# A change to a kernel

A Trainium2 kernel in raw Bass for eight cores. Each change is traced through the code before it is run; then its result is given, and at the end why.

## The inputs

From the reference program:

~~~python
kernel_name = 'mk_macaron_d1_jaxref_r4_82e7c3'
_drawn_inputs = setup_inputs
def setup_inputs(seed: int=0):
    np.random.seed(seed)
    _w = jnp.asarray
    def _L0_attn_setup():
        import jax, jax.numpy as jnp
        import numpy as np
        B, L, E, H = (1, 1024, 256, 16)
        D = E // H
        EPS = 1e-06
        key = jax.random.key(seed)
        k1, k2, k3 = jax.random.split(key, 3)
        x = jax.random.normal(k1, (B, L, E), dtype=jnp.float32)
        qkv_w = jax.random.normal(k2, (E, 3 * E), dtype=jnp.float32) / np.sqrt(E)
        qkv_b = jnp.zeros((3 * E,), dtype=jnp.float32)
        out_w = jax.random.normal(k3, (E, E), dtype=jnp.float32) / np.sqrt(E)
        out_b = jnp.zeros((E,), dtype=jnp.float32)
        return {'x': x, 'qkv_w': qkv_w, 'qkv_b': qkv_b, 'out_w': out_w, 'out_b': out_b}
    _L0_attn_in = _L0_attn_setup()
    def _L0_ffn_setup():
        import jax, jax.numpy as jnp
        import numpy as np
        DIM = 256
        HIDDEN = 768
        SCALE = 1.0 / 127.0
        def _dequant(w_int, dtype):
            return w_int.astype(dtype) * jnp.asarray(SCALE, dtype)
        key = jax.random.key(seed)
        k_x, k_g, k_u, k_d = jax.random.split(key, 4)
        x = jax.random.normal(k_x, (4, 512, DIM), dtype=jnp.float32)
        w_gate = jax.random.randint(k_g, (HIDDEN, DIM), -127, 128, dtype=jnp.int32)
        w_up = jax.random.randint(k_u, (HIDDEN, DIM), -127, 128, dtype=jnp.int32)
        w_down = jax.random.randint(k_d, (DIM, HIDDEN), -127, 128, dtype=jnp.int32)
        return {'x': x, 'w_gate': w_gate, 'w_up': w_up, 'w_down': w_down}
    _L0_ffn_in = _L0_ffn_setup()
    _d = {'L0_attn_x': _L0_attn_in['x'], 'L0_attn_qkv_w': _L0_attn_in['qkv_w'], 'L0_attn_qkv_b': _L0_attn_in['qkv_b'], 'L0_attn_out_w': _L0_attn_in['out_w'], 'L0_attn_out_b': _L0_attn_in['out_b'], 'L0_ffn_w_gate': _L0_ffn_in['w_gate'], 'L0_ffn_w_up': _L0_ffn_in['w_up'], 'L0_ffn_w_down': _L0_ffn_in['w_down']}
    _x0 = _d['L0_attn_x']
    _d['L0_attn_x'] = jax.random.normal(jax.random.fold_in(jax.random.key(seed), 1), (8, 1024, 256), dtype=_x0.dtype)
    del _x0
    return _d
def setup_inputs(seed=0):
    import zlib
    import numpy as np
    out = dict(_drawn_inputs(seed))
    spreads = {'L0_attn_qkv_b': (0.0, 2.0), 'L0_attn_out_b': (0.0, 2.0)}
    factors = {'L0_attn_qkv_w': 24.792, 'L0_attn_out_w': 8.0}
    for name, (base, spread) in spreads.items():
        noise = np.random.default_rng([zlib.crc32(name.encode()), seed]).standard_normal(out[name].shape)
        drawn = base * np.exp(spread * noise) if base else spread * noise
        out[name] = jnp.asarray(drawn.astype(out[name].dtype))
    for name, factor in factors.items():
        out[name] = (out[name] * factor).astype(out[name].dtype)
    return out
~~~

## The kernel

This version passes the check below. Parts that the changes do not touch are left out, as marked.

~~~python
from contextlib import ExitStack
import concourse.bass as bass
from concourse import mybir
FP32 = mybir.dt.float32
FP16 = mybir.dt.float16
I32 = mybir.dt.int32
ALU = mybir.AluOpType
ACT = mybir.ActivationFunctionType
AX = mybir.AxisListType
CORES = 8
P = 128
L, E, H = 1024, 256, 16
D = E // H
F = 768
HALF = L // 2
T = HALF // P
PAIR = 2 * P
SUB = P // 2
GROUP = 32
KE = E // P
KF = F // P
# ... lines 22 to 28 left out
LIMITS = ((128.0, 0.0), (128.0, 0.0), (128.0, 0.0), (16.0, 2.0 ** -6), (16.0, 2.0 ** -6), (4096.0, 0.0))
NL = len(LIMITS)
GATE, UP = 0, 1
# ... lines 32 to 43 stand in the diff
N_LN = 6
N_GU = 2 * NS
N_DN = 8
N_CH = 2 * T
N_SUB = 2 * N_CH
N_PROJ = 8
N_VP = 4
def build(nc, x, w_gate, w_up, w_down, w_qkv, b_cols, b_v, w_out, b_out, out):
    x_t = x.rearrange("(h t p) e -> h p t e", h=2, p=P)
    out_t = out.rearrange("(h t p) e -> h p t e", h=2, p=P)
    with ExitStack() as ctx:
        def sb(name, shape, dt=FP32):
            return ctx.enter_context(nc.sbuf_tensor(name, shape, dt))
        def sem(name):
            return ctx.enter_context(nc.semaphore(name))
        ps = ctx.enter_context(nc.psum_tensor("ps", [P, 8, 512], FP32))
# ... lines 60 to 66 left out
        bqk_up = sb("bqk_up", [P, 4])
        bv = sb("bv", [P, E])
        bo = sb("bo", [P, E])
        ident = sb("ident", [P, P])
# ... lines 71 to 82 left out
        ones = sb("ones", [P, HALF])
# ... lines 84 to 98 left out
        within = sb("within", [1, 2 * NL])
        use_split = sb("use_split", [1, 1], I32)
        spare_act = sb("spare_act", [P, 1])
# ... lines 102 to 108 stand in the diff
        mean2 = sb("mean2", [P, T])
        gap = sb("gap", [P, T])
        gap2 = sb("gap2", [P, T])
# ... lines 112 to 115 left out
        silu = sb("silu", [P, 2, HALF])
        hT = sb("hT", [P, 2, KF, HALF])
        h32 = sb("h32", [P, 2, HALF])
# ... lines 119 to 131 stand in the diff
        no_state = sb("no_state", [P, GROUP])
        den = sb("den", [P, T, GROUP])
        den_tok = sb("den_tok", [P, T, GROUP])
        rden_tok = sb("rden_tok", [P, T, H])
# ... lines 136 to 141 stand in the diff
        oT16 = oT[:, :, :].bitcast(FP16).rearrange("p k (s n) -> p k s n", s=2)
        gate_up_loaded = [[sem(f"w_{name}_loaded_{i}") for i in range(2)] for name in ("gate", "up")]
        w_down_loaded = sem("w_down_loaded")
# ... lines 145 to 150 left out
        consts_ready = sem("consts_ready")
# ... lines 152 to 168 left out
        xn_ready = sem("xn_ready")
# ... lines 170 to 174 left out
        silu_done = sem("silu_done")
        h_done = sem("h_done")
# ... lines 177 to 179 left out
        res_done = sem("res_done")
        xb_done = sem("xb_done")
        proj_done = sem("proj_done")
        relu_done = sem("relu_done")
        min_done = sem("min_done")
        elu_done = sem("elu_done")
        kq_done = sem("kq_done")
        vp_done = sem("vp_done")
        v_done = sem("v_done")
        kt_done = sem("kt_done")
        ktok_done = sem("ktok_done")
        qz_done = sem("qz_done")
        kcum_done = sem("kcum_done")
        z_done = sem("z_done")
        den_done = sem("den_done")
        den_copied = sem("den_copied")
        rden_ready = sem("rden_ready")
        s_done = sem("s_done")
        masked = sem("masked")
# ... lines 199 to 212 left out
        res2_done = sem("res2_done")
# ... lines 214 to 221 left out
        def v_pair(keys, t, f, g):
            return v_tok[keys, t, f * 8 + 2 * g:f * 8 + 2 * g + 2, 0:D]
        def v_padded(keys, t, h):
            flat = v_tok[keys, t].rearrange("p h d -> p (h d)")
            at = 2 * D * h - D * (h % 2)
            return flat[:, at:at + 2 * D]
# ... lines 228 to 263 left out
        def _(pool):
            nc.gpsimd.memset(zeros16[:, :], 0.0).then_inc(zeros_ready, 1)
            nc.gpsimd.memset(minus_half[:, :], -0.5)
# ... lines 267 to 289 stand in the diff
                        s = n % NS
                        pool.wait_ge(h_hi_done, b * N_GU + (n + 1))
                        nc.gpsimd.tensor_tensor(hT16[:, s // KF, s % KF, 1, :], h32[:, n % 2, :],
                                                hT16[:, s // KF, s % KF, 0, :], ALU.subtract).then_inc(h_lo_done, 1)
            def lo_of_o(split, b, n):
                if split:
                    tok = slice(n % T * P, n % T * P + P)
                    pool.wait_ge(o_hi_done, b * N_CH + (n + 1))
                    nc.gpsimd.tensor_tensor(oT16[:, :, 1, tok], o32[:, :, tok], oT16[:, :, 0, tok],
                                            ALU.subtract).then_inc(o_lo_done, 1)
            def program(split, b):
                ln = b * N_LN
                pow_rstd(ln + 1)
                lo_of_h(split, b, (0,))
# ... lines 304 to 326 stand in the diff
                lo_of_h(split, b, range(18, 2 * NS - 1))
            program(True, 0)
            again_unless_within(pool, program)
        @block.scalar
        def _(act):
            def float16_of(j, i):
# ... lines 333 to 335 left out
                nc.scalar.activation(w16[:, :, cols], w[:, :, cols].bitcast(I32), ACT.Copy).then_inc(ready, 1)
# ... lines 337 to 340 left out
            def copy_xt(split, h, at):
                for i in range(2):
                    tok = slice(i * PAIR, i * PAIR + PAIR)
                    dst = xT16[:, h, :, 0, tok] if split else xT[:, h, :, tok]
                    act.wait_ge(xt_done, 2 * (at - 1) + i + 1)
                    nc.scalar.activation(dst, ps[:, XT_BANK[(at - 1) % N_LN] + i, :].rearrange("p (k n) -> p k n", k=KE),
                                         ACT.Copy).then_inc(xt_copied, 1)
            def gate(split, b, steps):
                for n in steps:
                    s = n % NS
                    act.wait_ge(gate_done, b * N_GU + (n + 1))
                    act.wait_ge(h_done, b * N_GU + (n - 1 + 2))
                    nc.scalar.activation(silu[:, n % 2, :], ps[:, GATE, :], ACT.Silu,
                                         scale=W_SCALE / XN_UP).then_inc(silu_done, 1)
                    if split:
# ... lines 356 to 365 stand in the diff
                        nc.scalar.activation(elu_m[:, 0, :], src, ACT.Relu, bias=minus_bqk[:, j:j + 1],
                                             scale=-c_att).then_inc(relu_done, 1)
                    else:
                        act.wait_ge(min_done, b * 4 + (2 * h + j // 2 + 1))
                    nc.scalar.activation(elu_r[:, j % 2, :], src, ACT.Relu, bias=bqk[:, j:j + 1], scale=c_att)
                    if j % 2 == 0:
# ... lines 372 to 386 stand in the diff
                if h:
                    act.wait_ge(state_done, b * 2 + h)
                for a in range(2):
                    for v in range(2):
                        last = nc.scalar.activation(
# ... lines 392 to 394 left out
                last.then_inc(kv_done, 1)
            def copy_den(b, h):
                act.wait_ge(den_done, b * 2 + (h + 1))
                nc.scalar.activation(den[:, :, :], ps[:, DEN, 0:P].rearrange("p (c i) -> p c i", i=GROUP), ACT.Identity,
                                     bias=den_eps[:, 0:1]).then_inc(den_copied, 1)
            def repeat_rden(b, h):
                act.wait_ge(rtok_done, b * 2 + (h + 1))
                nc.scalar.activation(rden_rep[:, :, :],
                                     rden_tok[:, :, :].rearrange("p c h -> p (c h)").unsqueeze(2).broadcast_to([P, T * H, D]),
                                     ACT.Copy).then_inc(rrep_done, 1)
            def copy_rden(split, b, h):
# ... lines 406 to 412 stand in the diff
                    tok = slice(n % T * P, n % T * P + P)
                    act.wait_ge(o_done, b * N_CH + (n + 1))
                    nc.scalar.activation(oT16[:, :, 0, tok], o32[:, :, tok], ACT.Copy).then_inc(o_hi_done, 1)
            def load_table(func):
                nc.scalar.activation(spare_act[:, 0:1], zero[:, 0:1], func)
            def program(split, b):
# ... lines 419 to 422 left out
                gate(split, b, (0, 1, 2))
                if split:
                    hi_of_attention_weights()
                gate(split, b, (3,))
# ... lines 427 to 447 stand in the diff
                copy_den(b, 1)
                repeat_rden(b, 1)
# ... lines 450 to 468 left out
        def _(dve):
# ... lines 470 to 494 left out
            def ln_apply(src, at):
                dve.wait_ge(rstd_ready, at)
                if at > 1:
                    dve.wait_ge(xt_done, 2 * (at - 1))
                for t in range(T):
                    last = nc.vector.tensor_scalar(xn[:, t, :], src[:, t, :], mean[:, t:t + 1],
                                                   rstd[:, t:t + 1], ALU.subtract, ALU.mult)
                    if t % 2:
                        last.then_inc(xn_ready, 1)
# ... lines 504 to 520 left out
            def last_lo_of_h(split, b, n):
                if split:
                    s = n % NS
                    dve.wait_ge(h_hi_done, b * N_GU + (n + 1))
                    dve.wait_ge(h_lo_done, b * N_GU + (n + 2))
                    nc.vector.tensor_tensor(hT16[:, s // KF, s % KF, 1, :], h32[:, n % 2, :],
                                            hT16[:, s // KF, s % KF, 0, :], ALU.subtract).then_inc(h_lo_done, 1)
            def residual(split, b, ffn, h):
                for i in range(2):
                    src = (xr if ffn else xin)[:, h, 2 * i:2 * i + 2, :]
                    dve.wait_ge(dn_done, b * N_DN + (4 * ffn + 2 * h + i + 1))
                    nc.vector.scalar_tensor_tensor(out=xr[:, h, 2 * i:2 * i + 2, :],
                                                   in0=ps[:, DOWN + i, :].rearrange("p (t e) -> p t e", t=2),
                                                   scalar=0.5 * W_SCALE / (H_UP if split else 1.0), in1=src,
# ... lines 535 to 544 stand in the diff
                c_att = 1.0 / (XN_UP * (W_UP if split else 1.0))
# ... lines 546 to 552 stand in the diff
                last.then_inc(v_done, 1)
            def scan(b, h):
                for f in range(KE):
# ... lines 556 to 569 stand in the diff
                if h:
                    first = kv[:, :, :, :, 0:1].rearrange("p f v e m -> p (f v e) m")
# ... lines 572 to 574 left out
                nc.vector.tensor_tensor_scan(state[:, h].rearrange("p f x m -> p (f x m)"),
                                             resume[:, :, :].rearrange("p x m -> p (x m)"),
                                             kv[:, :, :, :, :].rearrange("p f v e m -> p (f v e m)"),
                                             0.0, ALU.mult, ALU.add).then_inc(state_done, 1)
# ... lines 579 to 584 left out
            def normalise(split, b, n):
                tok = slice(n % T * P, n % T * P + P)
                dve.wait_ge(rden_ready, b * 4 + (n // 2 + 1))
                dve.wait_ge(pv_done, b * N_CH + (n // T + 1) * T)
                nc.vector.tensor_tensor(
                    (o32 if split else oT)[:, :, tok].rearrange("p f (a q) -> p a f q", a=2),
                    ps[:, NUM:NUM + 2, n % T * P:n % T * P + P].rearrange("p a (f q) -> p a f q", f=KE),
                    rden[:, n % T].rearrange("p f (a q) -> p a f q", a=2), ALU.mult).then_inc(o_done, 1)
            def attention_residual(split, b, h):
                dve.wait_ge(xb_done, b * 2 + (h + 1))
                for i in range(2):
                    dve.wait_ge(op_done, b * N_VP + (2 * h + i + 1))
# ... lines 597 to 603 stand in the diff
                for q in range(4):
                    rows = slice(GROUP * q, GROUP * q + GROUP)
                    nc.vector.memset(quad[rows, :], float(GROUP * q))
                    nc.vector.memset(quad_sub[rows, :], float(GROUP * (q % 2)))
                dve.wait_ge(index_steps, 1)
                nc.vector.tensor_tensor_scan(iota[:, :], row_ones[:, :], row_ones[:, :], 0.0,
                                             ALU.mult, ALU.add).then_inc(index_steps, 1)
                dve.wait_ge(index_steps, 2)
                nc.vector.transpose(in_quad[:, :], iota[:, 0:GROUP]).then_inc(index_steps, 1)
# ... lines 613 to 631 left out
            def biases(split, b):
# ... lines 633 to 635 left out
                nc.vector.tensor_scalar(bqk_up[:, :], bqk[:, :], XN_UP * (W_UP if split else 1.0), None,
                                        ALU.mult).then_inc(bqk_up_ready, 1)
# ... lines 638 to 644 left out
            def compare_with_limits():
                dve.wait_ge(hits_counted, 1)
# ... lines 647 to 665 stand in the diff
            for i, (most, fewest) in enumerate(LIMITS):
                nc.vector.memset(upper[:, i:i + 1], most)
# ... lines 668 to 677 left out
            def program(split, b):
                ln = b * N_LN
                def step(*ns):
                    for n in ns:
                        gate_times_up(split, b, n)
# ... lines 683 to 709 left out
                residual(split, b, 0, 0)
                own(res_done, b * N_DN + 2 + 2)
                ln_stats(xr[:, 0], ln + 3)
                step(7)
# ... lines 714 to 757 stand in the diff
                own(res2_done, b * 4 + 4)
                ln_stats(xr[:, 1], ln + 6)
                step(16)
                ln_apply(xr[:, 1], ln + 6)
# ... lines 762 to 789 left out
        def _(pe):
            HI, LO = 0, 1
            pairs = ((HI, HI), (HI, LO), (LO, HI))
            def product(dst, terms):
                for i, (stationary, moving) in enumerate(terms):
                    last = nc.tensor.matmul(dst, stationary, moving, start=(i == 0), stop=(i == len(terms) - 1))
                return last
            def keep_clock(bank, count):
                for _ in range(count):
                    nc.tensor.matmul(ps[:, bank, :], zeros16[:, 0:P], zeros16[:, :], start=True, stop=True)
            def transpose_xn(at):
                for i in range(2):
                    pe.wait_ge(xn_ready, 2 * (at - 1) + i + 1)
                    for f in range(KE):
                        for t in (2 * i, 2 * i + 1):
                            col = f * PAIR + (t % 2) * P
                            last = nc.tensor.transpose(ps[:, XT_BANK[(at - 1) % N_LN] + i, col:col + P],
                                                       xn[:, t, f * P:f * P + P], ident[:, :])
                    last.then_inc(xt_done, 1)
            def wait_xt(split, at):
                pe.wait_ge(xt_copied, 2 * at)
                if split:
                    pe.wait_ge(xt_lo_done, 2 * at)
            def gate_up(split, b, n, parts=(0, 1)):
                h, m = divmod(n % NS, KF)
                cols = slice(m * P, m * P + P)
                for j in parts:
# ... lines 817 to 821 left out
                    else:
                        w = (wg, wu)[j]
                        terms = [(w[:, k, cols], xT[:, h, k, :]) for k in range(KE)]
# ... lines 825 to 831 left out
            def down(split, b, *steps):
                for n in steps:
# ... lines 834 to 838 left out
                    for i in range(2):
                        if k == 0:
                            pe.wait_ge(res_done, b * N_DN + (4 * ffn + 2 * h + i - 1 + 2))
                        for t in (2 * i, 2 * i + 1):
                            tok = slice(t * P, t * P + P)
                            dst = ps[:, DOWN + i, (t % 2) * E:(t % 2) * E + E]
                            parts = [hT16[:, h, k, r, tok] for r in (HI, LO)] if split else [hT[:, h, k, tok]]
                            for r, part in enumerate(parts):
                                last = nc.tensor.matmul(dst, part, (wd16 if split else wd)[:, k, :],
                                                        start=(k == 0 and r == 0 and t % 2 == 0), stop=(k == KF - 1),
# ... lines 849 to 869 stand in the diff
                        if split:
                            terms = [(xT16[:, h, k, s, tok], wqkv16[:, k, r, 2 * E:3 * E])
                                     for k in range(KE) for s, r in pairs]
                        else:
                            terms = [(xT[:, h, k, tok], wqkv[:, k, 2 * E:3 * E]) for k in range(KE)]
                        last = product(ps[:, V_BANK[h] + i, (t % 2) * E:(t % 2) * E + E], terms)
                    last.then_inc(vp_done, 1)
            def transpose_k(b, h):
                pe.wait_ge(kq_done, b * N_PROJ + (4 * h + 4 + 2))
                for i in range(2):
                    pe.wait_ge(v_done, b * N_VP + (2 * h + i + 1))
# ... lines 881 to 891 stand in the diff
                if i == 1:
                    pe.wait_ge(s_done, b * 2 * N_CH + (2 * n + 1))
                for f in range(KE):
                    for g in (2 * i, 2 * i + 1):
                        rows = slice(GROUP * g, GROUP * g + GROUP)
# ... lines 897 to 904 stand in the diff
                pe.wait_ge(ktok_done, b * N_VP + (2 * h + 2))
                if h:
                    pe.wait_ge(o_done, b * N_CH + T)
                for c in range(T):
                    for f in range(KE):
                        for g in range(4):
                            rows = slice(GROUP * g, GROUP * g + GROUP)
                            col = f * P + GROUP * g
                            at = (c * KE + f) * GROUP
# ... lines 914 to 920 stand in the diff
                pe.wait_ge(state_done, b * 2 + (h + 1))
                for c in range(T):
                    for f in range(KE):
                        for a in range(2):
                            at = c * P + a * SUB
                            m = 2 * c + a
                            for g in range(4):
                                rows = slice(GROUP * g, GROUP * g + GROUP)
                                if m:
                                    before = state[rows, h, f, :, m - 1]
# ... lines 931 to 937 stand in the diff
                c = n % T
                if c == 0:
                    pe.wait_ge(past_done, b * 2 + (n // T + 1))
                pe.wait_ge(masked, b * N_CH + (n + 1))
                for f in range(KE):
                    col = c * P + f * SUB
                    for v in range(2):
                        for g in range(4):
# ... lines 946 to 978 stand in the diff
                        pe.wait_ge(o_lo_done if split else o_done, b * N_CH + (T * h + t + 1))
                        if split:
                            terms = [(oT16[:, f, s, tok], wo16[:, f, r, :]) for f in range(KE) for s, r in pairs]
                        else:
                            terms = [(oT[:, f, tok], wo[:, f, :]) for f in range(KE)]
                        last = product(ps[:, OUT_BANK[h] + i, (t % 2) * E:(t % 2) * E + E], terms)
                    last.then_inc(op_done, 1)
            def program(split, b):
# ... lines 987 to 1005 left out
                down(split, b, 4, 5)
                gate_up(split, b, 7)
                gate_up(split, b, 8)
                down(split, b, 6)
# ... lines 1010 to 1078 stand in the diff
                down(split, b, 13)
                output(split, b, 1)
                gate_up(split, b, 15)
                gate_up(split, b, 16)
# ... lines 1083 to 1133 left out
~~~

## The check

Each version is built for the chip and then run in the instruction-level simulator with its race detector on. The run must end, and the outputs must be finite and agree with the reference within bounds. A version can fail by a data race, a semaphore race, a deadlock, NaN or inf, wrong values, a read of memory that it has not written, or a refusal by the build. The simulator fills memory that was never written with NaN and refuses most reads of bytes that still belong to an earlier tile. The race detector takes semaphore waits and drains, with what follows from them, as order. Queue order serves between TensorE's matmuls and transposes, except in the row-tile case below; on another engine it does not order a compute instruction's write after an earlier compute instruction's read, whatever the distance. It also counts as data races, when nothing orders them, two engines on one PSUM bank and 32-partition quadrant, reads included; two matmuls from different row tiles of one tiling mode into one bank and quadrant; and two Pool instructions in which different Q7 cores both read or both write the same 16 partitions, the cores being counted from each operand's start partition. A wait on an engine's compute instruction covers its earlier compute instructions. Most reads of SBUF or PSUM bytes last written under another tensor's name are refused, padding included.

## Change 1, to the kernel above

~~~diff
--- before.py
+++ after.py
@@ -32,12 +32,12 @@
 DOWN = 2
 SC = 4
 NUM = 6
-XT_BANK = (SC, SC, SC, DOWN, DOWN, SC)
-PROJ_BANK = (GATE, UP, SC, SC + 1)
-SC_BANK = (SC, SC, SC, SC, SC, DOWN, SC, SC)
-DEN = GATE
-V_BANK = (NUM, DOWN)
-OUT_BANK = (DOWN, SC)
+XT_BANK = (SC, SC, SC, DOWN, GATE, SC)
+PROJ_BANK = ((GATE, UP, SC, SC + 1), (GATE, UP, DOWN, DOWN + 1))
+DEN = DOWN
+V_BANK = (NUM, GATE)
+KT_BANK = (NUM, DOWN)
+OUT_BANK = (GATE, SC)
 WARM = (26, 3, 4, 4, 5, 4)
 NS = 2 * KF
 PARTS = (slice(0, 2 * P), slice(2 * P, F))
@@ -102,7 +102,6 @@
         spare = sb("spare", [P, 10])
         xin = sb("xin", [P, 2, T, E])
         xr = sb("xr", [P, 2, T, E])
-        xb = sb("xb", [P, 2, T, E])
         xn = sb("xn", [P, T, E])
         xT = sb("xT", [P, 2, KE, HALF])
         stats = sb("stats", [P, T, 6])
@@ -119,13 +118,10 @@
         elu_m = sb("elu_m", [P, 2, HALF])
         elu_e = sb("elu_e", [P, 2, HALF])
         elu_r = sb("elu_r", [P, 2, HALF])
-        kT = sb("kT", [P, KE, HALF])
-        qT = sb("qT", [P, KE, HALF])
-        qz = sb("qz", [P, KE, 2, HALF])
+        qz = sb("qz", [P, 2, KE, 2, HALF])
         kcum = sb("kcum", [P, 2, KE, HALF])
-        z = sb("z", [P, KE, HALF])
         k_tok = sb("k_tok", [P, T, E])
-        v_tok = sb("v_tok", [P, T, H, 2 * D])
+        v_tok = sb("v_tok", [P, 2 * T, H, 2 * D])
         scores = sb("scores", [P, 3, 2, 2, KE, 2, SUB])
         kv = sb("kv", [P, KE, 2, D, 2 * T])
         state = sb("state", [P, 2, KE, GROUP, 2 * T])
@@ -136,6 +132,9 @@
         rden = sb("rden", [P, T, KE, P])
         oT = sb("oT", [P, KE, HALF])
         o32 = sb("o32", [P, KE, HALF])
+        kT = hT[:, :, 0:KE]
+        qT = hT[:, :, KE:2 * KE]
+        z = hT[:, :, 2 * KE:3 * KE]
         rden_rep = elu_m[:, :, :].rearrange("p j n -> p (j n)").rearrange("p (x d) -> p x d", d=D)
         xT16 = xT[:, :, :, :].bitcast(FP16).rearrange("p h k (s n) -> p h k s n", s=2)
         hT16 = hT[:, :, :, :].bitcast(FP16).rearrange("p h k (s n) -> p h k s n", s=2)
@@ -267,23 +266,25 @@
             nc.gpsimd.memset(den_eps[:, :], DEN_EPS)
             nc.gpsimd.memset(zero[:, :], 0.0).then_inc(consts_ready, 1)
             nc.gpsimd.memset(ones[:, :], 1.0)
-            nc.gpsimd.memset(v_tok[:, :, :, :], 0.0).then_inc(consts_ready, 1)
+            nc.gpsimd.memset(v_tok[:, 0:T], 0.0)
+            nc.gpsimd.memset(v_tok[:, T:2 * T], 0.0).then_inc(consts_ready, 1)
             pool.wait_ge(consts_ready, 1)
             def pow_rstd(at):
                 pool.wait_ge(var_ready, at)
                 nc.gpsimd.tensor_tensor(rstd[:, :], var_eps[:, :], minus_half[:, :], ALU.pow).then_inc(rstd_ready, 1)
             def add_b_out(b, h):
-                pool.wait_ge(res_done, b * N_DN + (2 * h + 2 + 2))
-                nc.gpsimd.tensor_tensor(xb[:, h], xr[:, h], bo[:, :].unsqueeze(1).broadcast_to([P, T, E]),
+                pool.wait_ge(xn_ready, 2 * (b * N_LN + h + 3))
+                nc.gpsimd.tensor_tensor(xr[:, h], xr[:, h], bo[:, :].unsqueeze(1).broadcast_to([P, T, E]),
                                         ALU.add).then_inc(xb_done, 1)
-            def attention_in(b, h):
+            def second_heads(b, h):
                 for f in range(KE):
                     pool.wait_ge(kq_done, b * N_PROJ + (4 * h + f + 1 + 2))
-                    nc.gpsimd.tensor_tensor(qz[:, f, 1, :], qT[:, f, :],
+                    nc.gpsimd.tensor_tensor(qz[:, h, f, 1, :], qT[:, h, f, :],
                                             parity[:, 1:2].broadcast_to([P, HALF]), ALU.mult).then_inc(qz_done, 1)
+            def head_sums(b, h):
                 for f in range(KE):
                     pool.wait_ge(kcum_done, b * 4 + (2 * h + f + 1))
-                    nc.gpsimd.tensor_tensor(z[:, f, :], qT[:, f, :], kcum[:, h, f, :], ALU.mult).then_inc(z_done, 1)
+                    nc.gpsimd.tensor_tensor(z[:, h, f, :], qT[:, h, f, :], kcum[:, h, f, :], ALU.mult).then_inc(z_done, 1)
             def lo_of_h(split, b, steps):
                 if split:
                     for n in steps:
@@ -304,23 +305,20 @@
                 pow_rstd(ln + 2)
                 lo_of_h(split, b, range(1, 7))
                 pow_rstd(ln + 3)
-                lo_of_h(split, b, (7, 8, 9, 10))
-                attention_in(b, 0)
+                lo_of_h(split, b, range(7, 12))
+                second_heads(b, 0)
+                head_sums(b, 0)
+                pow_rstd(ln + 4)
                 add_b_out(b, 0)
-                lo_of_h(split, b, (11,))
-                pow_rstd(ln + 4)
-                lo_of_o(split, b, 0)
-                lo_of_o(split, b, 1)
-                lo_of_o(split, b, 2)
-                lo_of_o(split, b, 3)
-                attention_in(b, 1)
+                for n in range(T):
+                    lo_of_o(split, b, n)
+                second_heads(b, 1)
                 pow_rstd(ln + 5)
+                head_sums(b, 1)
                 add_b_out(b, 1)
                 lo_of_h(split, b, (12, 13))
-                lo_of_o(split, b, 4)
-                lo_of_o(split, b, 5)
-                lo_of_o(split, b, 6)
-                lo_of_o(split, b, 7)
+                for n in range(T, 2 * T):
+                    lo_of_o(split, b, n)
                 lo_of_h(split, b, (14, 15))
                 pow_rstd(ln + 6)
                 lo_of_h(split, b, (16,))
@@ -356,10 +354,10 @@
                         act.wait_ge(h_done, b * N_GU + (n + 1 + 2))
                         nc.scalar.activation(hT16[:, s // KF, s % KF, 0, :], h32[:, n % 2, :],
                                              ACT.Copy).then_inc(h_hi_done, 1)
-            def elu_parts(split, b, h):
+            def elu_parts(split, b, h, js=range(4)):
                 c_att = 1.0 / (XN_UP * (W_UP if split else 1.0))
-                for j in range(4):
-                    src = ps[:, PROJ_BANK[j], :]
+                for j in js:
+                    src = ps[:, PROJ_BANK[h][j], :]
                     act.wait_ge(proj_done, b * N_PROJ + (4 * h + j + 1))
                     act.wait_ge(kq_done, b * N_PROJ + (4 * h + j - 1 + 2))
                     if j % 2 == 0:
@@ -372,15 +370,17 @@
                         act.wait_ge(relu_done, b * 4 + (2 * h + j // 2 + 1))
                     nc.scalar.activation(elu_e[:, j % 2, :], elu_m[:, j % 2, :], ACT.Exp,
                                          scale=c_att if j % 2 else -1.0).then_inc(elu_done, 1)
-                for f in range(KE):
+                for f in js:
+                    if f >= KE:
+                        continue
                     act.wait_ge(kq_done, b * N_PROJ + (4 * h + f + 1 + 2))
-                    nc.scalar.activation(qz[:, f, 0, :], qT[:, f, :], ACT.Copy,
+                    nc.scalar.activation(qz[:, h, f, 0, :], qT[:, h, f, :], ACT.Copy,
                                          scale=parity[:, 0:1]).then_inc(qz_done, 1)
             def copy_k(b, h):
                 for i in range(2):
                     act.wait_ge(kt_done, b * N_VP + (2 * h + i + 1))
                     nc.scalar.activation(k_tok[:, 2 * i:2 * i + 2, :],
-                                         ps[:, V_BANK[h] + i, :].rearrange("p (t e) -> p t e", t=2),
+                                         ps[:, KT_BANK[h] + i, :].rearrange("p (t e) -> p t e", t=2),
                                          ACT.Copy).then_inc(ktok_done, 1)
             def copy_kv(b, h):
                 act.wait_ge(ku_done, b * 2 + (h + 1))
@@ -406,7 +406,7 @@
                 for i in range(2):
                     act.wait_ge(spread_done, b * 4 + (2 * h + i + 1))
                     nc.scalar.activation(rden[:, 2 * i:2 * i + 2],
-                                         ps[:, GATE + i, :].rearrange("p (c f q) -> p c f q", c=2, f=KE),
+                                         ps[:, DEN + i, :].rearrange("p (c f q) -> p c f q", c=2, f=KE),
                                          ACT.Copy, scale=O_UP if split else 1.0).then_inc(rden_ready, 1)
             def hi_of_o(split, b, n):
                 if split:
@@ -427,21 +427,19 @@
                 copy_xt(split, 1, ln + 2)
                 gate(split, b, range(4, 9))
                 copy_xt(split, 0, ln + 3)
-                gate(split, b, (9, 10))
+                gate(split, b, (9, 10, 11))
                 load_table(ACT.Exp)
                 elu_parts(split, b, 0)
-                load_table(ACT.Silu)
-                gate(split, b, (11,))
                 copy_k(b, 0)
                 copy_kv(b, 0)
-                load_table(ACT.Exp)
                 copy_den(b, 0)
+                repeat_rden(b, 0)
                 copy_xt(split, 1, ln + 4)
-                repeat_rden(b, 0)
                 copy_rden(split, b, 0)
+                elu_parts(split, b, 1, (0, 1))
                 for n in range(T):
                     hi_of_o(split, b, n)
-                elu_parts(split, b, 1)
+                elu_parts(split, b, 1, (2, 3))
                 load_table(ACT.Silu)
                 copy_k(b, 1)
                 copy_kv(b, 1)
@@ -535,10 +533,10 @@
                                                    op0=ALU.mult, op1=ALU.add).then_inc(res_done, 1)
             def min_of(b, h, j):
                 dve.wait_ge(proj_done, b * N_PROJ + (4 * h + j + 1))
-                nc.vector.tensor_scalar(elu_m[:, 1, :], ps[:, PROJ_BANK[j], :], bqk_up[:, j:j + 1], 0.0,
+                nc.vector.tensor_scalar(elu_m[:, 1, :], ps[:, PROJ_BANK[h][j], :], bqk_up[:, j:j + 1], 0.0,
                                         ALU.add, ALU.min).then_inc(min_done, 1)
             def q_or_k(b, h, j):
-                dst = (qT, kT)[j // 2][:, j % 2, :]
+                dst = (qT, kT)[j // 2][:, h, j % 2, :]
                 dve.wait_ge(elu_done, b * N_PROJ + (4 * h + j + 1))
                 nc.vector.tensor_tensor(dst, elu_e[:, j % 2, :], elu_r[:, j % 2, :], ALU.add).then_inc(kq_done, 1)
             def v_bank(split, b, h, i):
@@ -546,7 +544,7 @@
                 dve.wait_ge(vp_done, b * N_VP + (2 * h + i + 1))
                 for t in (2 * i, 2 * i + 1):
                     last = nc.vector.scalar_tensor_tensor(
-                        out=v_tok[:, t, :, 0:D],
+                        out=v_tok[:, T * h + t, :, 0:D],
                         in0=ps[:, V_BANK[h] + i, (t % 2) * E:(t % 2) * E + E].rearrange("p (h d) -> p h d", d=D),
                         scalar=c_att, in1=bv[:, :].rearrange("p (h d) -> p h d", d=D),
                         op0=ALU.mult, op1=ALU.add)
@@ -556,14 +554,14 @@
                     dve.wait_ge(kq_done, b * N_PROJ + (4 * h + 2 + f + 1 + 2))
                     if h:
                         dve.wait_ge(kcum_done, b * 4 + (f + 1))
-                    nc.vector.tensor_tensor_scan(kcum[:, h, f, :], ones[:, :], kT[:, f, :],
+                    nc.vector.tensor_tensor_scan(kcum[:, h, f, :], ones[:, :], kT[:, h, f, :],
                                                  kcum[:, 0, f, HALF - 1:HALF] if h else 0.0,
                                                  ALU.mult, ALU.add).then_inc(kcum_done, 1)
             def mask(b, n):
                 dve.wait_ge(s_done, b * 2 * N_CH + (2 * n + 2))
                 nc.vector.tensor_tensor(
                     scores[:, n % 3].rearrange("p w g f v q -> p (w g f v) q"),
-                    ps[:, SC_BANK[n]:SC_BANK[n] + 2, :].rearrange("p w (x q) -> p (w x) q", q=SUB),
+                    ps[:, SC:SC + 2, :].rearrange("p w (x q) -> p (w x) q", q=SUB),
                     causal_sub[:, :].unsqueeze(1).broadcast_to([P, H, SUB]), ALU.mult).then_inc(masked, 1)
             def states(b, h):
                 dve.wait_ge(kv_done, b * 2 + (h + 1))
@@ -597,7 +595,7 @@
                     nc.vector.scalar_tensor_tensor(out=xr[:, h, 2 * i:2 * i + 2, :],
                                                    in0=ps[:, OUT_BANK[h] + i, :].rearrange("p (t e) -> p t e", t=2),
                                                    scalar=1.0 / (O_UP * W_UP) if split else 1.0,
-                                                   in1=xb[:, h, 2 * i:2 * i + 2, :],
+                                                   in1=xr[:, h, 2 * i:2 * i + 2, :],
                                                    op0=ALU.mult, op1=ALU.add).then_inc(res2_done, 1)
             def identity():
                 nc.vector.memset(row_ones[:, :], 1.0).then_inc(index_steps, 1)
@@ -647,19 +645,19 @@
                 nc.vector.tensor_tensor(within[:, :], ps[0:1, NUM, 0:2 * NL], needed[:, :], ALU.is_ge).then_inc(check_steps, 1)
                 dve.wait_ge(check_steps, 2)
                 nc.vector.tensor_reduce(use_split[:, :], within[:, :], AX.X, ALU.min).then_inc(branch_ready, 1)
-            def projections_out(split, b, h):
+            def queries_out(b, h):
                 q_or_k(b, h, 0)
-                dve.wait_ge(consts_ready, 2)
                 dve.wait_ge(bqk_up_ready, b + 1)
                 min_of(b, h, 1)
                 q_or_k(b, h, 1)
+            def keys_out(b, h):
                 min_of(b, h, 3)
                 q_or_k(b, h, 2)
                 q_or_k(b, h, 3)
-            def values_and_scan(split, b, h):
+            def values_out(split, b, h):
+                dve.wait_ge(consts_ready, 2)
                 v_bank(split, b, h, 0)
                 v_bank(split, b, h, 1)
-                scan(b, h)
             def own(sem_, count):
                 dve.wait_ge(sem_, count)
             nc.vector.memset(no_state[:, :], 0.0)
@@ -714,44 +712,43 @@
                 ln_apply(xr[:, 0], ln + 3)
                 step(8)
                 lo_of_xt(split, 0, ln + 3)
-                step(9, 10)
-                projections_out(split, b, 0)
-                values_and_scan(split, b, 0)
-                step(11)
+                step(9, 10, 11)
+                queries_out(b, 0)
+                keys_out(b, 0)
+                values_out(split, b, 0)
+                scan(b, 0)
+                residual(split, b, 0, 1)
+                own(res_done, b * N_DN + 4 + 2)
                 mask(b, 0)
-                residual(split, b, 0, 1)
+                ln_stats(xr[:, 1], ln + 4)
                 states(b, 0)
-                own(res_done, b * N_DN + 4 + 2)
-                ln_stats(xr[:, 1], ln + 4)
                 mask(b, 1)
                 ln_apply(xr[:, 1], ln + 4)
                 reciprocals(b, 0)
                 mask(b, 2)
                 lo_of_xt(split, 1, ln + 4)
                 mask(b, 3)
-                normalise(split, b, 0)
-                normalise(split, b, 1)
-                normalise(split, b, 2)
-                normalise(split, b, 3)
-                projections_out(split, b, 1)
+                queries_out(b, 1)
+                for n in range(T):
+                    normalise(split, b, n)
+                keys_out(b, 1)
+                values_out(split, b, 1)
+                scan(b, 1)
                 attention_residual(split, b, 0)
                 own(res2_done, b * 4 + 2)
+                mask(b, 4)
                 ln_stats(xr[:, 0], ln + 5)
-                values_and_scan(split, b, 1)
-                mask(b, 4)
-                ln_apply(xr[:, 0], ln + 5)
                 states(b, 1)
                 mask(b, 5)
+                ln_apply(xr[:, 0], ln + 5)
                 reciprocals(b, 1)
+                mask(b, 6)
                 lo_of_xt(split, 0, ln + 5)
-                mask(b, 6)
+                mask(b, 7)
                 step(12)
-                mask(b, 7)
                 step(13)
-                normalise(split, b, 4)
-                normalise(split, b, 5)
-                normalise(split, b, 6)
-                normalise(split, b, 7)
+                for n in range(T, 2 * T):
+                    normalise(split, b, n)
                 step(14)
                 attention_residual(split, b, 1)
                 step(15)
@@ -849,21 +846,24 @@
                                                         skip_group_check=True)
                         if k == KF - 1:
                             last.then_inc(dn_done, 1)
-            def project_qk(split, b, h):
-                last_step = KF + 4 if h == 0 else NS - 1
-                for j in range(4):
+            def project_qk(split, b, h, js=range(4)):
+                for j in js:
                     col = j * P
                     if split:
                         terms = [(wqkv16[:, k, s, col:col + P], xT16[:, h, k, r, :])
                                  for k in range(KE) for s, r in pairs]
                     else:
                         terms = [(wqkv[:, k, col:col + P], xT[:, h, k, :]) for k in range(KE)]
-                    if j == 0:
-                        pe.wait_ge(silu_done, b * N_GU + last_step + 1)
-                    if j == 1:
-                        pe.wait_ge(h_done, b * N_GU + last_step + 1 + 2)
-                    product(ps[:, PROJ_BANK[j], :], terms).then_inc(proj_done, 1)
+                    if h == 0 and j == 0:
+                        pe.wait_ge(silu_done, b * N_GU + NS)
+                    if h == 0 and j == 1:
+                        pe.wait_ge(h_done, b * N_GU + NS + 2)
+                    if h == 1 and j == 2:
+                        pe.wait_ge(rden_ready, b * 4 + 2)
+                    product(ps[:, PROJ_BANK[h][j], :], terms).then_inc(proj_done, 1)
             def project_v(split, b, h):
+                if h:
+                    pe.wait_ge(kq_done, b * N_PROJ + (4 * h + 2 + 2))
                 for i in range(2):
                     for t in (2 * i, 2 * i + 1):
                         tok = slice(t * P, t * P + P)
@@ -881,11 +881,12 @@
                     for t in (2 * i, 2 * i + 1):
                         for f in range(KE):
                             col = (t % 2) * E + f * P
-                            last = nc.tensor.transpose(ps[:, V_BANK[h] + i, col:col + P],
-                                                       kT[:, f, t * P:t * P + P], ident[:, :])
+                            last = nc.tensor.transpose(ps[:, KT_BANK[h] + i, col:col + P],
+                                                       kT[:, h, f, t * P:t * P + P], ident[:, :])
                     last.then_inc(kt_done, 1)
             def score(b, n, i):
                 if i == 0 and n % T == 0:
+                    pe.wait_ge(kq_done, b * N_PROJ + (4 * (n // T) + 4 + 2))
                     pe.wait_ge(qz_done, b * 8 + (4 * (n // T) + 4))
                 if i == 0 and n > 0:
                     pe.wait_ge(masked, b * N_CH + (0, 1, 2, 3, 4, 4, 5, 7)[n])
@@ -897,8 +898,8 @@
                         col = i * KE * P + f * P
                         for a in range(2):
                             at = n % T * P + a * SUB
-                            last = nc.tensor.matmul(ps[a * SUB:a * SUB + SUB, SC_BANK[n] + g % 2, col:col + P],
-                                                    kT[rows, f, at:at + SUB], qz[rows, f, :, at:at + SUB],
+                            last = nc.tensor.matmul(ps[a * SUB:a * SUB + SUB, SC + g % 2, col:col + P],
+                                                    kT[rows, n // T, f, at:at + SUB], qz[rows, n // T, f, :, at:at + SUB],
                                                     start=True, stop=True)
                 last.then_inc(s_done, 1)
             def key_values(b, h):
@@ -914,7 +915,7 @@
                             for a in range(2):
                                 keys = slice(a * SUB, a * SUB + SUB)
                                 last = nc.tensor.matmul(ps[rows, NUM + a, at:at + GROUP],
-                                                        k_tok[keys, c, col:col + GROUP], v_pair(keys, c, f, g),
+                                                        k_tok[keys, c, col:col + GROUP], v_pair(keys, T * h + c, f, g),
                                                         start=True, stop=True)
                 last.then_inc(ku_done, 1)
             def past(b, h):
@@ -931,7 +932,7 @@
                                 else:
                                     before = state[rows, 0, f, :, 2 * T - 1] if h else no_state[rows, :]
                                 last = nc.tensor.matmul(ps[rows, NUM + a, c * P + f * SUB:c * P + f * SUB + SUB],
-                                                        before, qT[rows, f, at:at + SUB],
+                                                        before, qT[rows, h, f, at:at + SUB],
                                                         start=(c == 0 and f == 0), stop=False, skip_group_check=True)
                 last.then_inc(past_done, 1)
             def values(b, n):
@@ -946,33 +947,35 @@
                             for a in range(2):
                                 keys = slice(a * SUB, a * SUB + SUB)
                                 last = nc.tensor.matmul(ps[GROUP * g:GROUP * g + GROUP, NUM + a, col:col + SUB],
-                                                        v_padded(keys, c, 8 * f + 2 * g + v),
+                                                        v_padded(keys, n, 8 * f + 2 * g + v),
                                                         scores[keys, n % 3, g % 2, g // 2, f, v, :],
                                                         start=False, stop=True, skip_group_check=True)
                 last.then_inc(pv_done, 1)
-            def denominators(b, h, n):
+            def denominators(b, h):
                 pe.wait_ge(z_done, b * 4 + (2 * h + 2))
-                pe.wait_ge(silu_done, b * N_GU + n + 1)
+                if h == 0:
+                    pe.wait_ge(res_done, b * N_DN + 4 + 2)
+                else:
+                    pe.wait_ge(ktok_done, b * N_VP + 4)
                 for f in range(KE):
                     for j in range(4):
                         rows = slice(GROUP * j, GROUP * j + GROUP)
                         last = nc.tensor.matmul(ps[rows, DEN, 0:P], head_sel[:, f, :],
-                                                z[:, f, :].rearrange("p (c j i) -> p j c i", j=4, i=GROUP)[:, j],
+                                                z[:, h, f, :].rearrange("p (c j i) -> p j c i", j=4, i=GROUP)[:, j],
                                                 start=(f == 0), stop=(f == KE - 1), skip_group_check=True)
                 last.then_inc(den_done, 1)
-            def spread(b, h, n):
+            def spread(b, h):
                 pe.wait_ge(rrep_done, b * 2 + (h + 1))
-                pe.wait_ge(h_done, b * N_GU + n + 1 + 2)
                 for c in range(T):
                     for f in range(KE):
                         last = nc.tensor.transpose(
-                            ps[:, GATE + c // 2, (c % 2) * E + f * P:(c % 2) * E + f * P + P],
+                            ps[:, DEN + c // 2, (c % 2) * E + f * P:(c % 2) * E + f * P + P],
                             rden_rep[:, c * H + 8 * f:c * H + 8 * f + 8, :].rearrange("p h d -> p (h d)"), ident[:, :])
                     if c % 2:
                         last.then_inc(spread_done, 1)
             def output(split, b, h):
                 if h == 0:
-                    pe.wait_ge(res_done, b * N_DN + 4 + 2)
+                    pe.wait_ge(v_done, b * N_VP + 4)
                 for i in range(2):
                     for t in (2 * i, 2 * i + 1):
                         tok = slice(t * P, t * P + P)
@@ -1010,69 +1013,61 @@
                 transpose_xn(ln + 3)
                 gate_up(split, b, 9)
                 gate_up(split, b, 10)
+                gate_up(split, b, 11)
                 wait_xt(split, ln + 3)
                 if split:
                     pe.wait_ge(split_ready, 2)
                 project_qk(split, b, 0)
                 project_v(split, b, 0)
-                down(split, b, 7)
-                pe.wait_ge(elu_done, b * N_PROJ + 2)
-                gate_up(split, b, 11)
+                down(split, b, 7, 8, 9, 10, 11)
+                score(b, 0, 0)
                 transpose_k(b, 0)
-                score(b, 0, 0)
-                down(split, b, 8)
                 score(b, 0, 1)
-                down(split, b, 9, 10)
                 key_values(b, 0)
-                down(split, b, 11)
                 score(b, 1, 0)
-                denominators(b, 0, 11)
+                denominators(b, 0)
                 score(b, 1, 1)
                 past(b, 0)
                 values(b, 0)
                 score(b, 2, 0)
                 values(b, 1)
                 score(b, 2, 1)
+                pe.wait_ge(den_copied, b * 2 + 1)
                 transpose_xn(ln + 4)
+                score(b, 3, 0)
                 values(b, 2)
-                score(b, 3, 0)
-                spread(b, 0, 11)
                 score(b, 3, 1)
+                wait_xt(split, ln + 4)
+                spread(b, 0)
+                project_qk(split, b, 1, (0, 1))
                 values(b, 3)
-                pe.wait_ge(rden_ready, b * 4 + 2)
-                wait_xt(split, ln + 4)
-                pe.wait_ge(masked, b * N_CH + T)
-                project_qk(split, b, 1)
+                project_qk(split, b, 1, (2, 3))
+                project_v(split, b, 1)
                 output(split, b, 0)
-                pe.wait_ge(res2_done, b * 4 + 2)
-                project_v(split, b, 1)
-                keep_clock(NUM, WARM[4])
+                score(b, 4, 0)
                 transpose_k(b, 1)
-                score(b, 4, 0)
-                keep_clock(UP, WARM[5])
                 score(b, 4, 1)
                 key_values(b, 1)
                 score(b, 5, 0)
-                denominators(b, 1, 11)
+                denominators(b, 1)
                 score(b, 5, 1)
+                transpose_xn(ln + 5)
                 past(b, 1)
-                pe.wait_ge(masked, b * N_CH + 6)
-                transpose_xn(ln + 5)
                 values(b, 4)
                 score(b, 6, 0)
+                spread(b, 1)
                 values(b, 5)
                 score(b, 6, 1)
-                spread(b, 1, 11)
-                values(b, 6)
-                score(b, 7, 0)
-                pe.wait_ge(rden_ready, b * 4 + 4)
                 wait_xt(split, ln + 5)
                 gate_up(split, b, 12, (0,))
+                score(b, 7, 0)
+                values(b, 6)
+                gate_up(split, b, 12, (1,))
                 score(b, 7, 1)
-                gate_up(split, b, 12, (1,))
                 gate_up(split, b, 13, (0,))
                 values(b, 7)
                 gate_up(split, b, 13, (1,))
+                pe.wait_ge(rden_ready, b * 4 + 4)
                 down(split, b, 12)
                 gate_up(split, b, 14, (0,))
                 gate_up(split, b, 14, (1,))
~~~

### Trace

1. The diff, hunk by hunk.
- Banks: `SC_BANK` is gone; `PROJ_BANK` is per half; `DEN` moves to DOWN (2); V goes to NUM/GATE, k transposes to NUM/DOWN, output to GATE/SC; `XT_BANK` entry 5 is GATE.
- SBUF: `xb`, `kT`, `qT`, `z` are removed; `qz` and `v_tok` double; `kT`, `qT`, `z` become views of `hT`.
- Pool: the `v_tok` memset is split; `add_b_out` works in place on `xr`; `attention_in` is split in two; the order changes.
- ACT: `elu_parts` takes `js`; `copy_k` uses `KT_BANK`; `copy_rden` uses `DEN`; the order changes.
- DVE: indices gain `h`; `mask` reads `SC:SC + 2`; `projections_out` is split; the order changes.
- PE: waits in `project_qk`, `project_v`, `denominators`, `spread`, `output` change; `score` always writes `SC + g % 2`; the order changes.

2. Space. Removed: `xb` 8 KiB, and `kT`, `qT`, `z` 4 KiB each, 20 KiB. Added: `qz` 8 KiB and `v_tok` 4*16*32*4 = 8 KiB. The total falls.

3. Are the views of `hT` safe? `kT[:, h]` is slots 0-1, `qT` slots 2-3, `z` slots 4-5 of half h. Half 0 is first overwritten by `q_or_k` on DVE after `residual(split, b, 0, 0)`, which waits on `dn_done` for half 0, so PE has read steps 0-5. Half 1 is overwritten in `queries_out(b, 1)`, after `residual(split, b, 0, 1)`. In the other direction, step 12 writes slot 0 of half 0 after DVE's `mask(b, 3)`, whose `s_done` comes after every score of half 0. The DVE scan that read kT 0 is ordered through `kcum_done`, `z_done`, `den_done` and the chain to `rden_ready`. `qT` slots are rewritten at steps 14-15 and `z` slots at 16-17, after `normalise` 0-3 has waited for work that follows `past(b, 0)` and `denominators(b, 0)` on PE. This closes.

4. `v_tok` and `ones`. The first memset has no increment, but the second raises `consts_ready` to 2 and a wait on it covers the earlier one. `values_out` waits for 2 before `v_bank`, and `scan` follows it. `v_padded(keys, n, ...)` has n = 0..7, matching `T * h + t`. Closed.

5. `xr` in place. Pool waits for `xn_ready` 2*(b*6+h+3): for h = 0 that is the end of `ln_apply(xr[:, 0], ln + 3)`, for h = 1 that of ln+4. The DVE residual waits for `xb_done` before reading and writing. Closed.

6. `elu_m` and `rden_rep` share bytes. `repeat_rden(b, 0)` writes it, `spread(b, 0)` reads it on PE, and `elu_parts(b, 1)` and `min_of` write it only after `proj_done` of half 1, which PE raises after the spread. Closed.

7. Banks 0-3. `project_qk` half 0 waits for `silu_done` 12 (GATE) and `h_done` 12+2 (UP). `denominators(b, 0)` on bank 2 waits for `res_done` +6, both residual halves. `transpose_xn(ln + 4)` follows `den_copied`; `spread(b, 0)` follows `wait_xt`; half 1's j = 2 waits for `rden_ready` 2. V of half 1 in GATE/UP waits for `kq_done` 4+2+2, output 0 for `v_done` 4, and `transpose_xn(ln + 5)` for `xn_ready`, which follows the residual that read GATE/UP. `denominators(b, 1)` waits for `ktok_done` 4. All close.

8. Banks 4-5 under `score`. Half 0's projections j = 2, 3 leave SC through `kq_done` 4+2, now waited for at n = 0. For later n the unchanged line is `pe.wait_ge(masked, b * N_CH + (0, 1, 2, 3, 4, 4, 5, 7)[n])`. Now every score n writes banks 4 and 5, so score n overwrites what `mask(b, n-1)` reads, and `masked` must be at least n.
- n = 1: wait 1. n = 3: wait 3. n = 4: wait 4. These suffice.
- n = 5: wait 4, while mask 4 makes the count 5. Before the change `SC_BANK[5]` was DOWN, so score 5 used banks 2-3 and 4 was enough. Now it does not cover mask 4.
- n = 6: wait 5, while mask 5 makes it 6; score 5 was in DOWN then, and is in SC now.
- n = 7: wait 7, sufficient.

9. Does anything else order score(5, 0) after mask 4? PE order is `score(b, 4, 1)`, `key_values(b, 1)`, `score(b, 5, 0)`. `key_values` waits for `ktok_done` 4 and `o_done` T. `ktok_done` comes from ACT `copy_k(b, 1)`, which waits on `kt_done` from PE's `transpose_k(b, 1)`, itself waiting on `kq_done` and `v_done` of half 1. On DVE those come from `keys_out(b, 1)` and `values_out(split, b, 1)`, both before `mask(b, 4)`. `o_done` T is from `normalise` 3, earlier still. The next DVE work is scan, attention residual, then mask 4, so no semaphore PE has consumed lies after mask 4. The `masked` wait of 4 is met by mask 3.

10. The accesses: `mask(b, 4)` reads `ps[:, SC:SC + 2, :]`, all columns and partitions. Score(5, 0) with i = 0 writes columns 0-255 on both partition halves of banks 4 and 5. That is the same bytes, and the same bank and quadrant, from TensorE and VectorE. The Trainium skill's PSUM page says the hardware does not arbitrate such a pair and raises a collision error. Mask 4 could also read score 5 data.

11. Could a later wait repair score 6? `past(b, 1)` waits for `state_done`, raised in `states(b, 1)` before mask 5; `values(b, 4)` waits for `masked` 5. The spread comes after score(6, 0). `transpose_xn(ln + 5)` before it waits for `xn_ready` of ln+5, and on DVE `ln_apply(xr[:, 0], ln + 5)` follows `mask(b, 5)`. By queue order plus that wait, mask 5 is covered: a wait on a DVE instruction covers its earlier ones. So score 6 closes through `transpose_xn(ln + 5)`, and the fault stands only at score 5.

12. Does a deadlock come first? Pool reaches `second_heads(b, 1)` after `lo_of_o` 0-3, needing `o_hi_done` from ACT's `hi_of_o`, which needs `normalise` 0-3; these need PE `values(b, 3)`, which sits before `project_qk(split, b, 1, (2, 3))` and after j = 0, 1. DVE `queries_out(b, 1)` needs just those two and ACT's `elu_parts(b, 1, (0, 1))`, issued before `hi_of_o`. `score(b, 4, 0)` needs `qz_done` of half 1, from Pool after these. `pow_rstd(ln + 5)` follows mask 4, which needs only score 4; `head_sums(b, 1)` then serves `denominators(b, 1)`, after score 5 on PE. No cycle.

13. Weighing: the only fault found is the stale threshold for n = 5, unordered in every schedule and reached in the split pass. Wrong values would be secondary to it. Forecast: a data race, with the write of `score(b, 5, 0)` into banks 4-5 against the read of `mask(b, 4)`.

Verdict before the run: it fails with a data race (chance of passing: 3 in 100).

### Result

The version failed with a data race.

~~~text
PsumBankConflict: PSUM bank conflict (core 0): PE WRITE(ps) and the earlier DVE READ(ps) both use PSUM bank 4, partitions 0-31, and nothing orders them: the earlier instruction is DVE instruction #173 and engine PE is only synchronized with DVE instructions through #168.
Prior Instruction I-1022 : DVE TensorTensor wait:S[s_done]>=10 out=[dt.float32@scores_set+1024:[[3072, 128], [1, 1024]]] in=[dt.float32@ps_set+2048:[[4096, 128], [1, 1024]], dt.float32@causal_sub_set:[[64, 128], [0, 16], [1, 64]]] op=AluOpType.mult  update:S[masked]++1
Current Instruction I-2428 :  PE Matmult wait:S[masked]>=4 out=[dt.float32@ps_set+2048:[[4096, 64], [1, 128]]] in=[dt.float32@qz_set+2176:[[4096, 32], [512, 2], [1, 64]], dt.float32@hT_set+3200:[[6144, 32], [1, 64]]] start_tensor_calc=True stop_tensor_calc=True tile_size=(32, 64) tile_position=(0, 0) 
~~~

## Trying a fix

Steps 8 to 10 found it: I-1022, with `s_done` >= 10, is `mask(b, 4)`; I-2428 is `score(b, 5, 0)` into bank 4, held only by `masked` >= 4. Every score needs a threshold of n. Entry 6 has the same slip, hidden by `transpose_xn(ln + 5)`.

~~~diff
--- before.py
+++ after.py
@@ -890,5 +890,5 @@
                     pe.wait_ge(qz_done, b * 8 + (4 * (n // T) + 4))
                 if i == 0 and n > 0:
-                    pe.wait_ge(masked, b * N_CH + (0, 1, 2, 3, 4, 4, 5, 7)[n])
+                    pe.wait_ge(masked, b * N_CH + n)
                 if i == 1:
                     pe.wait_ge(s_done, b * 2 * N_CH + (2 * n + 1))
~~~

Score n now waits for mask n-1, the last reader of banks 4 and 5. Mask 4 needs both parts of score 4 and `output(split, b, 0)`; mask 5 needs score 5 and `key_values(b, 1)`. All are issued on PE before the longer waits, so no cycle arises. No space or increment changes. Bank hand-overs, the `hT` views and the slots of `scores` also close where recounted; the left-out lines and a fault hidden behind this first message remain the risk. Chance of passing: 86 in 100.

The patched version passed the check.

The run confirms that the raised threshold cures the fault in the simulator; the patched version was not run on a chip. `mask(b, 4)` and `score(b, 5, 0)` can no longer overlap, and the whole change stays. "Every score needs a threshold of n" is too wide: n = 0 has no such wait, and for n = 6 the `xn_ready` wait already covered mask 5. That entry adds no order, and no run tested it alone.

## Why change 1 failed

The deciding rule is in the check and in the Trainium skill's PSUM page: two engines on one bank and quadrant need an order, and the chip does not arbitrate. Before the change `SC_BANK[5]` was DOWN, so score 5 stayed off the banks that mask 4 read. A chip could be harmed (not run) by `PSUM_COLLISION` and wrong data.

The trace in hindsight. Steps 8 to 10 decided it, and they hold. Step 12 is loose in two places. `denominators(b, 1)` stands between `score(b, 5, 0)` and `score(b, 5, 1)`, not after all of score 5. `mask(b, 4)` needs more than score 4: on DVE it stands behind `attention_residual(split, b, 0)`, which needs `output(split, b, 0)` and `add_b_out(b, 0)`. PE and Pool issue both before anything that waits for mask 4, so its finding of no cycle does not change. Step 9's order of scan, attention residual, then mask 4 agrees with the gap from #168 to #173. Step 11 rightly closes score 6 through `xn_ready` of ln+5, though the patched version raises that threshold too, so its run does not test that closure alone. The patched version leaves the lines of steps 3 to 7 and 12 unchanged, so their closures stand in the simulator. Step 3 does not treat the later rewriting of half 1 of `hT`.

To carry over. When a change merges rotating PSUM banks into one fixed pair, recompute for each entry of the hand-tuned wait table the count that covers the last reader of that bank, because a smaller count may have been right only for the old rotation. A smaller count is still safe where another wait already covers that reader, as for n = 6 here.
